# Causal mask of the query-major score maxima: diagonal units that hold several heads move from a PE mask matmul to a VectorE add-and-max in steps 2 to 7

A Trainium2 kernel in raw Bass, reviewed for correctness before it was run.

## The reference

~~~python
import numpy as np
import jax
import jax.numpy as jnp
def _softmax(x, axis=-1):
    return jax.nn.softmax(x, axis=axis)
def _gelu(x):
    return jax.nn.gelu(x, approximate=True)
def _silu(x):
    return jax.nn.silu(x)
def _sigmoid(x):
    return jax.nn.sigmoid(x)
def _layernorm(x, axis=-1, eps=1e-05):
    m = jnp.mean(x, axis=axis, keepdims=True)
    v = jnp.var(x, axis=axis, keepdims=True)
    return (x - m) / jnp.sqrt(v + eps)
def _scatter_add(tgt, idx, src, axis=0):
    return tgt.at[idx].add(src)
def _segment_sum(src, seg, n):
    return jax.ops.segment_sum(src, seg, n)
kernel_name = 'mk_hybrid_d1_jaxref_r8_02cb15'
def setup_inputs(seed: int=0):
    np.random.seed(seed)
    _w = jnp.asarray
    def _L0_attn_a_setup():
        import jax, jax.numpy as jnp
        import numpy as np
        E = 256
        H = 16
        D = E // H
        B = 4
        N = 256
        key = jax.random.key(seed)
        ks = jax.random.split(key, 5)
        scale_qkv = 1.0 / np.sqrt(E)
        scale_fc = 1.0 / np.sqrt(E)
        return {'x': jax.random.normal(ks[0], (B, N, E), dtype=jnp.float32), 'w_qkv': jax.random.uniform(ks[1], (E, E + 2 * D), jnp.float32, -scale_qkv, scale_qkv), 'b_qkv': jax.random.uniform(ks[2], (E + 2 * D,), jnp.float32, -scale_qkv, scale_qkv), 'w_fc': jax.random.uniform(ks[3], (E, E), jnp.float32, -scale_fc, scale_fc), 'b_fc': jax.random.uniform(ks[4], (E,), jnp.float32, -scale_fc, scale_fc)}
    _L0_attn_a_in = _L0_attn_a_setup()
    def _L0_attn_b_setup():
        import jax, jax.numpy as jnp
        import numpy as np
        D_MODEL = 256
        N_HEADS = 16
        HEAD_DIM = D_MODEL // N_HEADS
        B, T = (2, 256)
        def _alibi_bias(n_heads: int, seq_len: int) -> jnp.ndarray:
            exponents = jnp.arange(1, n_heads + 1, dtype=jnp.float32)
            slopes = 0.5 ** (exponents * 8.0 / n_heads)
            pos = jnp.arange(seq_len, dtype=jnp.float32)
            rel = pos[None, :] - pos[:, None]
            bias = slopes[:, None, None] * rel[None]
            causal = pos[None, :] <= pos[:, None]
            return jnp.where(causal[None], bias, -jnp.inf)
        key = jax.random.key(seed)
        ks = jax.random.split(key, 5)
        s = 1.0 / np.sqrt(D_MODEL)
        x = jax.random.normal(ks[0], (B, T, D_MODEL), dtype=jnp.float32)
        Wq = jax.random.uniform(ks[1], (D_MODEL, D_MODEL), jnp.float32, -s, s)
        Wk = jax.random.uniform(ks[2], (D_MODEL, D_MODEL), jnp.float32, -s, s)
        Wv = jax.random.uniform(ks[3], (D_MODEL, D_MODEL), jnp.float32, -s, s)
        Wo = jax.random.uniform(ks[4], (D_MODEL, D_MODEL), jnp.float32, -s, s)
        return {'x': x, 'Wq': Wq, 'Wk': Wk, 'Wv': Wv, 'Wo': Wo}
    _L0_attn_b_in = _L0_attn_b_setup()
    def _L0_ffn_setup():
        import jax, jax.numpy as jnp
        import numpy as np
        B, S, D = (2, 256, 256)
        E = 8
        TOPK = 2
        H_SHARED = 1024
        H_ROUTED = 128
        STD = 0.02
        key = jax.random.key(seed)
        ks = jax.random.split(key, 7)
        return {'x': jax.random.normal(ks[0], (B, S, D), jnp.float32), 'w12': jax.random.normal(ks[1], (E, 2 * H_ROUTED, D), jnp.float32) * STD, 'w3': jax.random.normal(ks[2], (E, D, H_ROUTED), jnp.float32) * STD, 'router_w': jax.random.normal(ks[3], (E, D), jnp.float32) * STD, 'expert_bias': jnp.zeros((E,), jnp.float32), 'sw1': jax.random.normal(ks[4], (H_SHARED, D), jnp.float32) * STD, 'sw2': jax.random.normal(ks[5], (H_SHARED, D), jnp.float32) * STD, 'sw3': jax.random.normal(ks[6], (D, H_SHARED), jnp.float32) * STD}
    _L0_ffn_in = _L0_ffn_setup()
    _d = {'L0_attn_a_x': _L0_attn_a_in['x'], 'L0_attn_a_w_qkv': _L0_attn_a_in['w_qkv'], 'L0_attn_a_b_qkv': _L0_attn_a_in['b_qkv'], 'L0_attn_a_w_fc': _L0_attn_a_in['w_fc'], 'L0_attn_a_b_fc': _L0_attn_a_in['b_fc'], 'L0_attn_b_Wq': _L0_attn_b_in['Wq'], 'L0_attn_b_Wk': _L0_attn_b_in['Wk'], 'L0_attn_b_Wv': _L0_attn_b_in['Wv'], 'L0_attn_b_Wo': _L0_attn_b_in['Wo'], 'L0_ffn_w12': _L0_ffn_in['w12'], 'L0_ffn_w3': _L0_ffn_in['w3'], 'L0_ffn_router_w': _L0_ffn_in['router_w'], 'L0_ffn_expert_bias': _L0_ffn_in['expert_bias'], 'L0_ffn_sw1': _L0_ffn_in['sw1'], 'L0_ffn_sw2': _L0_ffn_in['sw2'], 'L0_ffn_sw3': _L0_ffn_in['sw3']}
    _x0 = _d['L0_attn_a_x']
    _d['L0_attn_a_x'] = jax.random.normal(jax.random.fold_in(jax.random.key(seed), 1), (2, 1024, 256), dtype=_x0.dtype)
    del _x0
    return _d
def reference(L0_attn_a_x, L0_attn_a_w_qkv, L0_attn_a_b_qkv, L0_attn_a_w_fc, L0_attn_a_b_fc, L0_attn_b_Wq, L0_attn_b_Wk, L0_attn_b_Wv, L0_attn_b_Wo, L0_ffn_w12, L0_ffn_w3, L0_ffn_router_w, L0_ffn_expert_bias, L0_ffn_sw1, L0_ffn_sw2, L0_ffn_sw3):
    def _L0_attn_a_ref(x, w_qkv, b_qkv, w_fc, b_fc):
        import jax, jax.numpy as jnp
        import numpy as np
        E = 256
        H = 16
        D = E // H
        B = 4
        N = 256
        b, n, _ = x.shape
        qkv = x @ w_qkv + b_qkv
        q = qkv[..., :E].reshape(b, n, H, D)
        k = qkv[..., E:E + D]
        v = qkv[..., E + D:]
        scores = jnp.einsum('bnhd,bmd->bhnm', q, k) / jnp.sqrt(jnp.float32(D))
        causal = jnp.triu(jnp.ones((n, n), dtype=bool), k=1)
        scores = jnp.where(causal, -jnp.inf, scores)
        attn = jax.nn.softmax(scores, axis=-1)
        out = jnp.einsum('bhnm,bmd->bnhd', attn, v)
        out = out.reshape(b, n, E)
        return out @ w_fc + b_fc
    def _L0_attn_b_ref(x, Wq, Wk, Wv, Wo):
        import jax, jax.numpy as jnp
        import numpy as np
        D_MODEL = 256
        N_HEADS = 16
        HEAD_DIM = D_MODEL // N_HEADS
        B, T = (2, 256)
        def _alibi_bias(n_heads: int, seq_len: int) -> jnp.ndarray:
            exponents = jnp.arange(1, n_heads + 1, dtype=jnp.float32)
            slopes = 0.5 ** (exponents * 8.0 / n_heads)
            pos = jnp.arange(seq_len, dtype=jnp.float32)
            rel = pos[None, :] - pos[:, None]
            bias = slopes[:, None, None] * rel[None]
            causal = pos[None, :] <= pos[:, None]
            return jnp.where(causal[None], bias, -jnp.inf)
        Bsz, Tlen, _ = x.shape
        H, D = (N_HEADS, HEAD_DIM)
        def split_heads(t):
            return t.reshape(Bsz, Tlen, H, D).transpose(0, 2, 1, 3)
        q = split_heads(x @ Wq.T)
        k = split_heads(x @ Wk.T)
        v = split_heads(x @ Wv.T)
        scale = jnp.sqrt(jnp.float32(D))
        scores = jnp.einsum('bhqd,bhkd->bhqk', q, k) / scale
        scores = scores + _alibi_bias(H, Tlen)[None]
        attn = jax.nn.softmax(scores, axis=-1)
        out = jnp.einsum('bhqk,bhkd->bhqd', attn, v)
        out = out.transpose(0, 2, 1, 3).reshape(Bsz, Tlen, H * D)
        return out @ Wo.T
    def _L0_ffn_ref(x, w12, w3, router_w, expert_bias, sw1, sw2, sw3):
        import jax, jax.numpy as jnp
        import numpy as np
        B, S, D = (2, 256, 256)
        E = 8
        TOPK = 2
        H_SHARED = 1024
        H_ROUTED = 128
        STD = 0.02
        b, s, d = x.shape
        g = x @ sw1.T
        u = x @ sw2.T
        shared_out = jax.nn.silu(g) * u @ sw3.T
        scores = jax.nn.sigmoid(x @ router_w.T)
        selection_scores = scores + expert_bias
        _, top_idx = jax.lax.top_k(selection_scores, TOPK)
        top_scores = jnp.take_along_axis(scores, top_idx, axis=-1)
        top_scores = top_scores / (top_scores.sum(-1, keepdims=True) + 1e-09)
        flat_x = x.reshape(-1, d)
        T = flat_x.shape[0]
        flat_idx = top_idx.reshape(T, TOPK)
        flat_sc = top_scores.reshape(T, TOPK)
        combine = jnp.zeros((T, E), x.dtype).at[jnp.arange(T)[:, None], flat_idx].add(flat_sc)
        h12 = jnp.einsum('td,ehd->teh', flat_x, w12)
        h1, h2 = jnp.split(h12, 2, axis=-1)
        h = jax.nn.silu(h1) * h2
        out_e = jnp.einsum('teh,edh->ted', h, w3)
        routed_out = jnp.einsum('ted,te->td', out_e, combine).reshape(b, s, d)
        return shared_out + routed_out
    x = L0_attn_a_x
    x = x + _L0_attn_a_ref(_layernorm(x, axis=-1), L0_attn_a_w_qkv, L0_attn_a_b_qkv, L0_attn_a_w_fc, L0_attn_a_b_fc)
    x = x + _L0_ffn_ref(_layernorm(x, axis=-1), L0_ffn_w12, L0_ffn_w3, L0_ffn_router_w, L0_ffn_expert_bias, L0_ffn_sw1, L0_ffn_sw2, L0_ffn_sw3)
    x = x + _L0_attn_b_ref(_layernorm(x, axis=-1), L0_attn_b_Wq, L0_attn_b_Wk, L0_attn_b_Wv, L0_attn_b_Wo)
    x = x + _L0_ffn_ref(_layernorm(x, axis=-1), L0_ffn_w12, L0_ffn_w3, L0_ffn_router_w, L0_ffn_expert_bias, L0_ffn_sw1, L0_ffn_sw2, L0_ffn_sw3)
    return x
_drawn_inputs = setup_inputs
def setup_inputs(seed=0):
    import zlib
    import numpy as np
    out = dict(_drawn_inputs(seed))
    spreads = {'L0_ffn_expert_bias': (0.0, 0.392)}
    factors = {'L0_ffn_w12': 3.013, 'L0_ffn_w3': 2.742, 'L0_ffn_router_w': 4.367}
    for name, (base, spread) in spreads.items():
        noise = np.random.default_rng([zlib.crc32(name.encode()), seed]).standard_normal(out[name].shape)
        drawn = base * np.exp(spread * noise) if base else spread * noise
        out[name] = jnp.asarray(drawn.astype(out[name].dtype))
    for name, factor in factors.items():
        out[name] = (out[name] * factor).astype(out[name].dtype)
    return out
~~~

## The kernel before

This version passed the check below.

Parts that the change does not touch are left out, as marked.

~~~python
from contextlib import ExitStack
import numpy as np
import concourse.bass as bass
from concourse import mybir
F32 = mybir.dt.float32
F32R = mybir.dt.float32r
BF16 = mybir.dt.bfloat16
U16 = mybir.dt.uint16
U32 = mybir.dt.uint32
ACT = mybir.ActivationFunctionType
ALU = mybir.AluOpType
AX = mybir.AxisListType
NB, N, E = 2, 1024, 256
H, D = 16, 16
P = 128
T = NB * N
TT = T // P
CH = 512
NCH = T // CH
TC = CH // P
KE = E // P
G = H // 4
STEPS = NB * G
QT = N // P
HALF = QT // 2
NEXP = 8
SHARED = 8
UNITS = SHARED + NEXP
FS = SHARED * NCH
RING = 4
SPAIRS = (2 * T // P + NEXP) // 2
SLOTS = 2 * SPAIRS * P
GBUFS = 8
PLACE = (3, 0, 1, 2)
RPAIRS = 4
POOL_EXPERTS = 6
LATE = 2 * SHARED - RING
ITEMS = [(u, 0) for u in range(3)] + [(u, 1) for u in range(3)] + [(u, c) for u in range(3, SHARED) for c in (0, 1)] + \
        [(u, c) for u in range(SHARED) for c in (2, 3)]
OPENING = 3
RANK_AT, FIND_AT = 6, 13
ROUTE_BEHIND = {3: (0,), 4: (1,), 5: (2,), 6: (4, 5), 7: (6,), 13: (7,), 14: (8,), 15: (9,)}
FIND_BEHIND = {8: (0, 1, 2), 9: (3,), 10: (4,), 11: (5,), 12: (6,), 13: (7,)}
FIND = 10
UNIT_IN_ROUTED = 4
EXPERT_BEHIND = {12: 6, 14: 7}
COMBINE_BEHIND = [{18: 3, 19: 3, 20: 3, 21: 1, 22: 3, 23: 3, 24: 1, 25: 1, 26: 1, 27: 3, 28: 3, 29: 3, 30: 3, 31: 1},
                  {**{e: 3 for e in range(18, 28)}, 28: 2}]
STATS_BEHIND = {21: 0, 24: 1}
NORMAL_BEHIND = {25: 0, 26: 1}
TURNED = {27: 0, 28: 1}
ROOTS_BEHIND = 18
WIDTH = 3 * E
ROUTE = 2 * TT + 32
EPS = 1e-5
NEG = -1e30
LEAST = -3e38
ROWS = 96
ALIBI = 6
GATES = 16
FAR = -32768.0
GROUPS = [(0, 3), (3, 2), (5, 1)]
LOAD_BEHIND = [1, 9, 17]
SBANKS = 3
KM_BANKS = (0, 1, 2)
SU_BANKS = (3, 6, 7)
def score_units():
    units = []
    for qt in range(QT):
        if qt >= HALF:
            units += [(qt, 0, j, 1, CH, False) for j in range(4)]
        width = P * (qt % HALF + 1)
        share = min(4, CH // width)
        units += [(qt, qt // HALF, j, share, width, True) for j in range(0, 4, share)]
    return units
SU = score_units()
def by_matmul(u):
    _, _, _, share, _, diagonal = SU[u]
    return diagonal and share > 1
NSU = len(SU) + 1
FIRST_HALF = sum(qt < HALF for qt, *_ in SU)
FIRST_BLOCKS = [((0, 0),), ((1, 0), (3, 0)), ((2, 0),),
                ((0, 1),), ((1, 1),), ((4, 1),), ((2, 1),), ((5, 1), (7, 1)), ((6, 1),), ((3, 1),)]
LATER_BLOCKS = [((0, 0),), ((0, 1),), ((1, 0), (3, 0)), ((4, 1),), ((2, 0), (6, 1)), ((1, 1),), ((5, 1), (7, 1)), ((2, 1),), ((3, 1),)]
HALF_BLOCKS = 3
HALF_PIECES = 4 * HALF_BLOCKS
FIRST_PIECES = 4 * len(FIRST_BLOCKS)
RING_OF_BLOCKS = 4
def blocks(s):
    return LATER_BLOCKS if s else FIRST_BLOCKS
def spans(s, q):
    found, at = [], 0
    for kt, part in blocks(s)[q]:
        lo, hi = max(CH * part, P * kt), CH * (part + 1)
        found.append((kt, part, lo, hi, at))
        at += hi - lo
    return found
def width_of(s, q):
    return sum(hi - lo for _, _, lo, hi, _ in spans(s, q))
def diagonals(s, q):
    return [at for kt, _, lo, _, at in spans(s, q) if lo == P * kt]
def masked_blocks(s):
    return [q for q in range(len(blocks(s))) if diagonals(s, q)]
def last_of(s, part):
    return max((q, i) for q, block in enumerate(blocks(s)) for i, (_, a) in enumerate(block) if a == part)
def block_base(S):
    return len(LATER_BLOCKS) * S + (len(FIRST_BLOCKS) - len(LATER_BLOCKS)) * len(range(0, S, STEPS))
def piece_base(S):
    return 4 * block_base(S)
def place_of_block(i):
    return next((s, i - block_base(s)) for s in reversed(range(STEPS)) if i >= block_base(s))
def unit_base(S):
    return NSU * S - len(range(0, S, STEPS))
ADDED = [u for u in range(len(SU)) if SU[u][5] and not by_matmul(u)]
def added_before(S, u):
    at = ADDED.index(u) - 2
    if at >= 0:
        return unit_base(S) + ADDED[at] + 1
    return unit_base(S - 1) + ADDED[at] + 1 if S else 0
def units_behind_pieces(l, lead):
    work = [np.array([width_of(s, n // 4) + P for n in range(4 * len(blocks(s)))], float) for s in range(STEPS)]
    at = np.concatenate([s + np.cumsum(w) / w.sum() for s, w in enumerate(work)])
    cost = np.array([share * width + P for _, _, _, share, width, _ in SU] + [4 * CH], float)
    through = np.cumsum(cost) / cost.sum()
    behind = [[] for _ in at]
    left = range(BEFORE_PIECES[l], len(SU))
    for i, u in enumerate(left):
        behind[(SECOND_AT[l] - 1) * i // len(left)].append((0, u))
    behind[SECOND_AT[l]] += [(1, 0), (0, NSU - 1)]
    for i in range(AHEAD[l]):
        behind[SECOND_AT[l] + (HALF_PIECES - SECOND_AT[l]) * i // AHEAD[l]].append((1, 1 + i))
    n = HALF_PIECES
    for u in range(1 + AHEAD[l], NSU):
        t = at[SECOND_AT[l]] + (SECOND_BY - at[SECOND_AT[l]]) * (u - AHEAD[l]) / (NSU - 1 - AHEAD[l])
        while at[n] < t - 1e-9:
            n += 1
        behind[n].append((1, u))
    for s in range(2, STEPS):
        for u, t in enumerate(s - 1 - lead + through):
            while at[n] < t - 1e-9 or u > 1 and n < FIRST_PIECES - 1:
                n += 1
            behind[n].append((s, u))
    return behind
BEFORE_PIECES = (20, 31)
SECOND_AT = (HALF_PIECES - 1, 7)
SECOND_BY = 0.98
AHEAD = (8, 8)
UNITS_BEHIND = [units_behind_pieces(l, 0.2) for l in range(2)]
FC_BEHIND = {10 + 3 * t: t for t in range(QT)}
PV_LAG = 2
PV_BEHIND = 1
INVERT_AT, DIVIDE_BEHIND = (6, 27), (2, 4)
QKV = [[("kv", 0), ("q", 0), ("q", 1)],
       [("q", 0), ("q", 1), ("k", 0), ("k", 1), ("v", 0), ("v", 1)]]
SPLIT = [3, 4]
PBUFS = 6
QKV_ORDER = [[(c, m) for c in range(NCH) for m in range(3)],
             [(c, m) for c in range(NCH) for m in range(6)]]
TURN_BEHIND = {(1, 3): 2, (1, 5): 3}
UNITS_BEHIND_GROUP = {(2, 0): (0, 2), (2, 1): (2, 4), (2, 2): (4, 6), (2, 3): (6, 9), (2, 4): (9, 11), (2, 5): (11, 13),
                      (3, 0): (13, 16), (3, 1): (16, 19), (3, 2): (19, 22), (3, 3): (22, 25), (3, 4): (25, 28), (3, 5): (28, 31)}
FIRST_BEHIND = (2, 5)
def qkv_index(l, c, m):
    return (l and NCH * len(QKV[0])) + QKV_ORDER[l].index((c, m))
PART_KINDS = [QKV[l][m][0] for l in range(2) for _ in range(NCH) for m in range(SPLIT[l])]
def part_slot(y, part):
# ... lines 167 to 179 left out
def wait(eng, sem, count):
    if not isinstance(count, int) or count > 0:
        eng.wait_ge(sem, count)
def split_product(pe, out, terms):
# ... lines 184 to 188 left out
def program(nc, x, w_a, b_a, fc_a, b_fc, w_b, fc_b, w_units, router, ebias, iota, consts, slopes, krows, out):
# ... lines 190 to 194 left out
    q_parts = [nc.dram_tensor(f"q_parts{l}", (NB, 3, D, H, N), BF16).ap() for l in range(2)]
    inverses = nc.dram_tensor("inverses", (2 * STEPS, 2, 4, CH), F32).ap()
    k_parts = [nc.dram_tensor(f"k_parts{l}", (NB, 3, D, (1, H)[l], N), BF16).ap() for l in range(2)]
    rows = nc.dram_tensor("rows", (T, E), F32).ap()
    outs = nc.dram_tensor("outs", (SLOTS, E), F32).ap()
    rows_v = rows.rearrange("(t p) e -> p t e", p=P)
    outs_v = outs.rearrange("(i a p) e -> i p a e", a=2, p=P)
    with ExitStack() as ctx:
        def sb(name, shape, dt):
            return ctx.enter_context(nc.sbuf_tensor(name, shape, dt))
        def sem(name):
            return ctx.enter_context(nc.semaphore(name))
# ... lines 207 to 213 left out
        cst = sb("cst", [P, 8, P], F32)
        later_keys = cst[:, 0:4, :].rearrange("p a m -> p (a m)")
        ident, before_it, all_ones = cst[:, 4, :], cst[:, 6, :], cst[:, 7, :]
        cstb = sb("cstb", [P, 3, P], BF16)
# ... lines 218 to 226 left out
        columns, own_row = steps_in[:, NEXP + TT + 2 * SPAIRS:-1], steps_in[:, -1:]
        share = sb("share", [P, 2, TT], F32)
        posf = sb("posf", [P, 2, TT], F32)
        pos = sb("pos", [P, 2, TT], U32)
# ... lines 231 to 247 left out
        ctx.enter_context(nc.sbuf_tensor("arena", [P, base[-1] - nc.sbuf_base], mybir.dt.uint8))
# ... lines 249 to 267 left out
        idf, ssum = (nc.alloc_sbuf_tensor_at(n, shape, F32, offset=at + 5632 + 256 * m)
                     for m, (n, shape) in enumerate((("idf", [P, TT, 2]), ("ssum", [P, 4, TT]))))
        unread = [nc.alloc_sbuf_tensor_at(f"unread{n}", [P, CH], F32, offset=base[1] + (28 + 2 * n) * kb) for n in range(2)]
        few = nc.alloc_sbuf_tensor_at("few", [P, 6, NEXP], F32, offset=at + 6144)
        qs, ks = region(2, [(f"{n}s", [P, SBANKS, 4, N], BF16) for n in "qk"])
# ... lines 273 to 294 left out
        st_ps = [ctx.enter_context(nc.psum_tensor(f"st_ps{n}", [P, N], F32)) for n in range(2)]
        o_ps = ctx.enter_context(nc.psum_tensor("o_ps", [P, N], F32))
        su_ps = [ctx.enter_context(nc.psum_tensor(f"su_ps{n}", [P, CH], F32)) for n in range(2)]
# ... lines 298 to 325 left out
        half_in, first_in, turned_half, half_taken = [sem("half_in0"), sem("half_in1")], sem("first_in"), sem("turned_half"), sem("half_taken")
        su_ready, su_used, mc_done, nm_step, nm_done = (sem(n) for n in ("su_ready", "su_used", "mc_done", "nm_step", "nm_done"))
        st_ready, p_ready, pv_done, ou_done, inv_done, ot_done = (
            sem(n) for n in ("st_ready", "p_ready", "pv_done", "ou_done", "inv_done", "ot_done"))
# ... lines 330 to 351 left out
        def maxima_count(l, s, half):
            S = step_no(l, s)
# ... lines 354 to 390 left out
        def _(sp):
# ... lines 392 to 478 left out
            def attention(l):
# ... lines 480 to 508 left out
                for s in range(STEPS):
                    S = step_no(l, s)
# ... lines 511 to 526 left out
                S = step_no(l, STEPS - 1)
# ... lines 528 to 574 left out
        def _(pool):
            pool.memset(mhalf[:, :], -0.5).then_inc(ones_set, 1)
            pool.memset(zero[:, :], 0.0).then_inc(ones_set, 1)
            def rstds(p, first=0, end=NCH):
                for c in range(first, end):
                    t = slice(TC * c, TC * c + TC)
                    pool.wait_ge(ln_aggr, TT * p + TC * (c + 1))
                    pool.tensor_scalar(ve[:, t], mv[:, t, 1], EPS, None, ALU.add).then_inc(ln_var, 1)
                    pool.wait_ge(ln_var, NCH * p + c + 1)
                    pool.tensor_tensor(rstd[:, t], ve[:, t], mhalf[:, :], ALU.pow).then_inc(ln_rstd, 1)
# ... lines 585 to 592 left out
            def mask_exponentials(l, s):
                S = step_no(l, s)
                for i, q in enumerate(masked_blocks(s)):
# ... lines 596 to 610 left out
                    elif s and i in DIVIDE_BEHIND:
                        divide(l, s - 1, DIVIDE_BEHIND.index(i))
            def last_step(l, i):
                if i == 0:
# ... lines 615 to 623 left out
            def divide(l, s, part):
# ... lines 625 to 627 left out
                pool.wait_ge(inv_in, 64 * (2 * step_no(l, s) + part + 1))
                own = ot[:, g // 2, n0:n0 + CH]
                if g % 2 == 0:
                    pool.tensor_tensor(own, ou[:, half], inv[:, 0, half], ALU.mult).then_inc(ot_done, 1)
                else:
                    n = 2 * ((STEPS // 2 - 1) * l + s // 2) + part
                    pool.tensor_tensor(ou[:, half], ou[:, half], inv[:, 1, half], ALU.mult).then_inc(spread_done, 1)
                    pool.wait_ge(spread_done, n + 1)
                    pool.tensor_tensor(own, own, ou[:, half], ALU.add).then_inc(ot_done, 1)
            def add_bias(first, end):
                pool.wait_ge(wfc_in, 32)
                for t in range(first, end):
                    pool.wait_ge(xn_done, t + 1)
                    pool.tensor_tensor(xs[:, t, :], xs[:, t, :], bias_fc[:, :], ALU.add).then_inc(bias_added, 1)
            def split_weights(n, hi, lo, m):
                if n:
# ... lines 644 to 713 left out
        def _(pe):
            def transpose_chunk(p, c):
# ... lines 716 to 720 left out
                for k in range(KE):
                    out_b, before = tr_bank(p, c, k)
                    if before is not None:
                        pe.wait_ge(xtl_done, KE * NCH * p + before + 1)
                    for t in range(TC):
# ... lines 726 to 770 left out
                                            yb[0:32, c % 2, P * t:P * t + P], ident[0:32, 0:32])
                    last.then_inc(vt_done, 1)
            def qkv_b():
                pe.wait_ge(w_split, 6)
                pe.wait_ge(h_done, FS)
                for c, m in QKV_ORDER[1]:
                    if c >= 2 and m == 0:
                        pe.wait_ge(xtl_done, KE * (2 * NCH + c + 1))
                    qkv_group(1, c, m)
                    if (c, m) in TURN_BEHIND:
                        transpose_chunk(2, TURN_BEHIND[c, m])
                    for u in range(*UNITS_BEHIND_GROUP.get((c, m), (0, 0))):
                        query_major(1, 0, u)
                    if (c, m) == FIRST_BEHIND:
                        transpose_half(1, 0)
            def key_stack(l, s):
                return (lambda j: ks[:, s // G, 0, :]) if l == 0 else (lambda j: ks[:, s % SBANKS, j, :])
            def query_major(l, s, u):
                qt, half, j0, share, width, _ = SU[u]
                n = unit_base(step_no(l, s)) + u
                if s and u == 0:
                    pe.wait_ge(stk_in[s % SBANKS], stk_count(l, s))
                    if l == 0 and s == G:
                        pe.wait_ge(keys_in[1], 16 * (len(GROUPS) + 1))
                if s == 0 and u in (0, FIRST_HALF):
                    pe.wait_ge(half_in[u // FIRST_HALF], 16 * (2 * len(GROUPS) * (l + 1) + l))
                if s == 0 and u == 0:
                    pe.wait_ge(keys_in[0], 16 * (l + 1))
                    if l:
                        pe.wait_ge(xtl_done, KE * (2 * NCH + NCH))
                if l == 0 and s == 0 and u in (1, 2):
                    pe.wait_ge(rest_done, split_index(0, NCH - 1, u) + 1)
                out_b = bank[SU_BANKS[n % len(SU_BANKS)]]
                wait(pe, su_used, n - len(SU_BANKS) + 1)
                rows = ROWS + l * ALIBI
                for a in range(share):
                    c0 = a * width
                    last = pe.matmul(out_b[:, c0:c0 + width], query_columns(s, slice(0, rows), j0 + a, P * qt, P * qt + P),
                                     key_stack(l, s)(j0 + a)[0:rows, CH * half:CH * half + width],
                                     start=True, stop=not by_matmul(u))
                    if by_matmul(u):
                        last = pe.matmul(out_b[:, c0 + width - P:c0 + width], identb, mask_q, start=False, stop=True)
                last.then_inc(su_ready, 1)
            def transpose_half(l, half):
                S = step_no(l, 0)
                if half:
                    pe.wait_ge(mc_done, S + 1)
                else:
                    pe.wait_ge(su_used, unit_base(S) + FIRST_HALF)
                if l == 0 and half == 0:
                    pe.wait_ge(vc_done, NCH)
                if l and half == 0:
                    pe.wait_ge(xtl_done, KE * (2 * NCH + NCH))
                pe.transpose(bank[4 + half][0:16, 0:P], mab[:, 1, half, :, :].rearrange("p j t -> p (j t)"), ident).then_inc(turned_half, 1)
            def transpose_maxima(l, s):
                S = step_no(l, s)
                n = unit_base(S) + NSU - 1
                pe.wait_ge(mc_done, S + 1)
                pe.wait_ge(su_used, n - len(SU_BANKS) + 1)
                pe.transpose(bank[SU_BANKS[n % len(SU_BANKS)]][0:32, 0:P], mc[:, S % 2, :, :].rearrange("p j t -> p (j t)"), ident).then_inc(su_ready, 1)
            def key_major(l, s, q, j):
                n = piece_base(step_no(l, s)) + 4 * q + j
                if s == 0 and q == 0 and j == 0:
                    pe.wait_ge(first_in, 16 * 3 * (l + 1))
                if j == 0 and q == 0 and gated_step(l, s):
                    pe.wait_ge(gates_in, 32)
                if j == 0 and q == (0 if s else HALF_BLOCKS):
                    pe.wait_ge(max_in[s % SBANKS], max_count(l, s))
                wait(pe, p_ready, n - len(KM_BANKS) + 1)
                rows = ROWS + l * ALIBI + 3 + gated_step(l, s) * GATES
                out_b = bank[KM_BANKS[n % len(KM_BANKS)]]
                for kt, part, lo, hi, at in spans(s, q):
                    diagonal = lo == P * kt and not masks_after(l, s)
                    last = pe.matmul(out_b[:, at:at + hi - lo], key_stack(l, s)(j)[0:rows, P * kt:P * kt + P],
                                     query_columns(s, slice(0, rows), j, lo, hi), start=True, stop=not diagonal)
                    if diagonal:
                        last = pe.matmul(out_b[:, at:at + P], identb, mask_k, start=False, stop=True)
                last.then_inc(st_ready, 1)
            def values(l, s, q):
                S = step_no(l, s)
# ... lines 851 to 861 left out
            def attention(l):
# ... lines 863 to 870 left out
                for n in range(piece_base(STEPS)):
# ... lines 872 to 876 left out
                    key_major(l, s, q, j)
                    if j == PV_BEHIND and i >= PV_LAG and i not in [*range(HALF_BLOCKS, HALF_BLOCKS + PV_LAG),
                                                                    *range(len(FIRST_BLOCKS), len(FIRST_BLOCKS) + PV_LAG)]:
                        values(l, *place_of_block(i - PV_LAG))
                    for ahead, u in UNITS_BEHIND[l][n]:
                        if u < len(SU):
                            query_major(l, ahead, u)
                        elif ahead:
# ... lines 885 to 891 left out
            def output_projection(l, tt):
                n, t = divmod(TT * l + tt, 2)
                if tt == 0:
                    pe.wait_ge(wfc_in, 16 * (l + 2))
                    pe.wait_ge(su_used, unit_base(STEPS * (l + 1)))
                if tt in (0, QT, QT + HALF):
                    pe.wait_ge(ot_done, 2 * STEPS * l + {0: 2 * G, QT: 2 * STEPS - 1, QT + HALF: 2 * STEPS}[tt])
# ... lines 899 to 966 left out
            def down(f, e):
# ... lines 968 to 979 left out
                for t in range(TC):
# ... lines 981 to 984 left out
                    for n, (left, right) in enumerate(terms):
                        last = pe.matmul(out_b, left, right, start=u == 0 and n == 0 and t % 2 == 0,
                                         stop=u == SHARED - 1 and n == 2, skip_group_check=True)
                    if f and e == FS - 1 and t == 1:
                        last.then_inc(half_down, 1)
                last.then_inc(down_done, 1)
            def count_ranks(f):
                pe.wait_ge(rt_step, ROUTE * f + 2 * TT + 5)
                pe.wait_ge(h_done, FS * f + RANK_AT)
                taken = chosen[:, :, :].rearrange("p e t -> p (e t)")
                pe.matmul(rank_bank[:, 0:TT * NEXP], before_it, taken, start=True, stop=True)
                pe.matmul(rank_bank[:, TT * NEXP:2 * TT * NEXP], all_ones, taken, start=True, stop=True).then_inc(rank_done, 1)
            def find_sources(f):
                pe.wait_ge(find_step, FIND * f + FIND - 1)
# ... lines 999 to 1096 left out
        def _(act):
# ... lines 1098 to 1102 left out
            def qkv(l):
# ... lines 1104 to 1106 left out
                for c, m in QKV_ORDER[l]:
# ... lines 1108 to 1121 left out
                    else:
                        y = split_index(l, c, m)
                        bias = {"bias": bias_a[:, m:m + 1]} if l == 0 else {}
                        wait(act, parts_out[y % PBUFS], 16 * (y // PBUFS))
                        act.activation(hml[:, y % PBUFS, part_slot(y, 0), :], src, ACT.Identity, **bias).then_inc(high_done, 1)
                        if kind == "kv":
                            wait(act, vt_done, c - 1)
                            act.activation(yb[0:32, c % 2, :], src[0:32, :], ACT.Identity, bias=bias_a[0:32, m:m + 1]).then_inc(kv_copied, 1)
                            if c + 1 < NCH:
                                x_hi(0, c + 1)
# ... lines 1132 to 1155 left out
            def attention(l):
# ... lines 1157 to 1160 left out
                for s in range(STEPS):
                    S = step_no(l, s)
# ... lines 1163 to 1282 left out
        def _(dve):
# ... lines 1284 to 1310 left out
            def split(l, c, m):
                y = split_index(l, c, m)
                src, high = qkv_bank(qkv_index(l, c, m)), hml[:, y % PBUFS, part_slot(y, 0), :]
                dve.wait_ge(high_done, y + 1)
                if l == 0 and m == 0:
                    dve.wait_ge(kv_copied, c + 1)
                wait(dve, parts_done, y - 1)
                if l == 0:
                    dve.scalar_tensor_tensor(yr[:, y % 2, :], src, bias_a[:, m:m + 1], high, ALU.add, ALU.subtract).then_inc(rest_done, 1)
                else:
                    dve.tensor_tensor(yr[:, y % 2, :], src, high, ALU.subtract).then_inc(rest_done, 1)
            def take_values(c):
                n = qkv_index(0, c, 0)
                dve.wait_ge(vt_done, c + 1)
                src = bank[4 + n % 4][:, 0:32 * TC].rearrange("p (t m) -> p t m", m=32)[:, :, D:32]
                dve.tensor_copy(vp[:, TC * c:TC * c + TC, 0, 0:D], src)
                dve.tensor_copy(vp[:, TC * c:TC * c + TC, 4, D:32], src).then_inc(vc_done, 1)
            def qkv_a():
                stats(0, 0)
# ... lines 1330 to 1366 left out
                split(1, 1, 1)
                split(1, 1, 2)
                normalise(2, 3)
                split(1, 1, 3)
                lows(2, 2)
                lows(2, 3)
                split(1, 2, 0)
                maxima(1, 0, 0, 2)
                split(1, 2, 1)
                maxima(1, 0, 2, 4)
                split(1, 2, 2)
                maxima(1, 0, 4, 6)
                split(1, 2, 3)
                maxima(1, 0, 6, FIRST_HALF + 1)
                half_parts(1, 0)
                maxima(1, 0, FIRST_HALF + 1, 14)
                split(1, 3, 0)
                maxima(1, 0, 14, 17)
                split(1, 3, 1)
                maxima(1, 0, 17, 20)
                split(1, 3, 2)
                maxima(1, 0, 20, 23)
                split(1, 3, 3)
                maxima(1, 0, 23, NSU - 1)
            def maxima(l, s, first, end):
                for u in range(first, end):
                    maximum(l, s, u)
            def maximum(l, s, u):
                qt, half, j0, share, width, diagonal = SU[u]
                S = step_no(l, s)
                n = unit_base(S) + u
                dve.wait_ge(su_ready, n + 1)
                if s == 0 and qt < HALF:
                    to = mab[:, 1, 0, j0:j0 + share, qt]
                elif qt < HALF:
                    to = mc[:, S % 2, j0:j0 + share, qt]
                else:
                    to = mab[:, S % 2, half, j0:j0 + share, qt - HALF]
                src = bank[SU_BANKS[n % len(SU_BANKS)]][:, 0:share * width]
                if diagonal and not by_matmul(u):
                    wait(dve, su_used, added_before(S, u))
                    dve.tensor_tensor_reduce(unread[ADDED.index(u) % 2][:, 0:width], src, later_keys[:, CH - width:CH], 1.0, LEAST, ALU.add, ALU.max, to).then_inc(su_used, 1)
                else:
                    dve.tensor_reduce(to, src.rearrange("p (j k) -> p j k", j=share), AX.X, ALU.max).then_inc(su_used, 1)
            def negative_parts(src, rows, a, taken, count, done):
                dve.tensor_scalar(nmx[rows, a, 0, :], src, -1.0, None, ALU.mult).then_inc(nm_step, 1)
                dve.wait_ge(nm_step, 2 * done - 1)
                dve.scalar_tensor_tensor(nmr[rows, :], src, -1.0, nmx[rows, a, 0, :], ALU.mult, ALU.subtract).then_inc(taken, 1)
                dve.wait_ge(taken, count)
                dve.tensor_copy(nmx[rows, a, 1, :], nmr[rows, :]).then_inc(nm_step, 1)
                dve.wait_ge(nm_step, 2 * done)
                dve.tensor_tensor(nmx[rows, a, 2, :], nmr[rows, :], nmx[rows, a, 1, :], ALU.subtract).then_inc(nm_done, 1)
            def half_parts(l, half):
                S = step_no(l, 0)
                if half:
                    dve.wait_ge(su_used, unit_base(S) + NSU - 1)
                    dve.tensor_tensor(mab[:, 1, 1, :, :], mab[:, 0, 0, :, :], mab[:, 0, 1, :, :], ALU.max).then_inc(mc_done, 1)
                    maximum(l, 1, 0)
                dve.wait_ge(turned_half, 2 * l + half + 1)
                negative_parts(bank[4 + half][0:16, 0:P], slice(0, 16), half, half_taken, 2 * l + half + 1, maxima_count(l, 0, half))
            def maxima_parts(l, s):
                S = step_no(l, s)
                n = unit_base(S) + NSU - 1
                a = S % 2
                dve.wait_ge(su_used, n)
                dve.tensor_tensor(mc[:, a, :, HALF:QT], mab[:, a, 0, :, :], mab[:, a, 1, :, :], ALU.max).then_inc(mc_done, 1)
                dve.wait_ge(su_ready, n + 1)
                negative_parts(bank[SU_BANKS[n % len(SU_BANKS)]][0:32, 0:P], slice(0, 32), a, su_used, n + 1, maxima_count(l, s, 0))
            def invert(S, part):
                dve.wait_ge(sums_in, 16 * (2 * S + part + 1))
                dve.reciprocal(sums[:, 1, part, :], sums[:, 0, part, :]).then_inc(inv_done, 1)
            def divide_last(l, part):
                n0 = N * (NB - 1) + CH * part
                half = slice(CH * part, CH * part + CH)
                S = step_no(l, STEPS - 1)
                dve.wait_ge(inv_in, 64 * (2 * S + part + 1))
                dve.wait_ge(ot_done, 2 * S)
                own = ot[:, G // 2 - 1, n0:n0 + CH]
                dve.tensor_tensor(ou[:, half], ou[:, half], inv[:, 1, half], ALU.mult).then_inc(odd_done, 1)
                dve.wait_ge(odd_done, 2 * l + part + 1)
                dve.tensor_tensor(own, own, ou[:, half], ALU.add).then_inc(ot_done, 1)
            def attention(l):
                if l == 0:
# ... lines 1450 to 1463 left out
            def add_projection(l, q):
# ... lines 1465 to 1468 left out
                pair = xs[:, 2 * q:2 * q + 2, :].rearrange("p t e -> p (t e)")
                dve.tensor_tensor(pair, bank[6 + n % 2], pair, ALU.add).then_inc(fc_added, 1)
            def between(l):
                p = 2 * l + 1
# ... lines 1473 to 1501 left out
            def route(f, stage):
# ... lines 1503 to 1510 left out
                if stage == 0:
                    dve.wait_ge(router_in, 32)
                    dve.wait_ge(rt_used, f + 1)
                    dve.tensor_tensor(sel[:, :, :], sc[:, :, :], each(ebb[:, :]), ALU.add).then_inc(rt_step, 1)
                    dve.wait_ge(rt_step, done + 1)
                    for t in range(TT):
                        dve.max(top[:, t, :], sel[:, t, :]).then_inc(rt_step, 1)
                if stage == 1:
                    dve.wait_ge(rt_step, done + 1 + TT)
# ... lines 1520 to 1522 left out
                if stage == 2:
# ... lines 1524 to 1528 left out
                    dve.wait_ge(rt_step, done + 3)
                    dve.tensor_tensor(by_token(chosen[:, :, :]), eq0[:, :, :], eq1[:, :, :], ALU.add).then_inc(rt_step, 1)
                done += 4
                if stage == 3:
# ... lines 1533 to 1535 left out
                if stage == 4:
                    dve.wait_ge(rank_used, f + 1)
                    dve.tensor_tensor_scan(cum[:, :, :].rearrange("p e t -> p (e t)"), all_ones, filled[:, :, :].rearrange("p e t -> p (e t)"),
                                           0.0, ALU.mult, ALU.add).then_inc(rt_step, 1)
                    dve.tensor_reduce(few[:, 0, :], filled[:, :, :], AX.X, ALU.add).then_inc(rt_step, 1)
                    dve.wait_ge(rt_step, done + 3)
                    dve.tensor_tensor(over[:, :, :], few[:, 0, :].unsqueeze(2).to_broadcast([P, NEXP, TT]),
# ... lines 1543 to 1545 left out
                if stage == 5:
                    dve.wait_ge(rt_step, done)
                    dve.tensor_reduce(few[:, 2, :], over[:, :, :], AX.X, ALU.add).then_inc(rt_step, 1)
                    dve.tensor_tensor(cum[:, :, :], cum[:, :, :], filled[:, :, :], ALU.subtract).then_inc(rt_step, 1)
                    dve.wait_ge(rt_step, done + 2)
                    dve.tensor_tensor_scan(few[:, 3, :], all_ones[:, 0:NEXP], few[:, 2, :], 0.0, ALU.mult, ALU.add).then_inc(rt_step, 1)
                    dve.tensor_tensor(cum[:, :, :], cum[:, :, :], rank[:, :, :], ALU.add).then_inc(rt_step, 1)
                    dve.wait_ge(rt_step, done + 4)
                    dve.tensor_tensor(few[:, 4, :], few[:, 3, :], few[:, 2, :], ALU.subtract).then_inc(rt_step, 1)
                    dve.wait_ge(rt_step, done + 5)
                    dve.scalar_tensor_tensor(few[:, 5, :], few[:, 4, :], float(P), few[:, 1, :], ALU.mult, ALU.subtract).then_inc(rt_step, 1)
                    dve.wait_ge(rt_step, done + 6)
                    dve.tensor_tensor(cum[:, :, :], cum[:, :, :], few[:, 5, :].unsqueeze(2).to_broadcast([P, NEXP, TT]), ALU.add).then_inc(rt_step, 1)
                done += 7
                if stage == 6:
# ... lines 1561 to 1563 left out
                    dve.wait_ge(rt_step, done + 2)
                    dve.tensor_reduce(posf[:, 0, :], sel[:, :, :], AX.X, ALU.add).then_inc(rt_step, 1)
                    dve.tensor_reduce(posf[:, 1, :], top[:, :, :], AX.X, ALU.add).then_inc(rt_step, 1)
                    dve.wait_ge(rt_step, done + 4)
                    dve.tensor_copy(pos[:, :, :], posf[:, :, :]).then_inc(pos_done, 1)
                done += 4
                if stage == 7:
                    dve.tensor_tensor(eq0[:, :, :], eq0[:, :, :], sc[:, :, :], ALU.mult).then_inc(rt_step, 1)
                    dve.tensor_tensor(eq1[:, :, :], eq1[:, :, :], sc[:, :, :], ALU.mult).then_inc(rt_step, 1)
                    dve.wait_ge(rt_step, done + 2)
                    dve.tensor_reduce(ssum[:, 0, :], eq0[:, :, :], AX.X, ALU.add).then_inc(rt_step, 1)
                    dve.tensor_reduce(ssum[:, 1, :], eq1[:, :, :], AX.X, ALU.add).then_inc(rt_step, 1)
                done += 4
                if stage == 8:
                    dve.tensor_tensor(tail[:, :, :], tile_nos.unsqueeze(2).to_broadcast([P, 2 * SPAIRS, NEXP]),
                                      few[:, 3, :].unsqueeze(1).to_broadcast([P, 2 * SPAIRS, NEXP]), ALU.is_ge).then_inc(rt_step, 1)
                    dve.wait_ge(rt_step, done + 1)
                    dve.tensor_reduce(owner[:, 0, :], tail[:, :, :], AX.X, ALU.add).then_inc(rt_step, 1)
                    dve.wait_ge(rt_step, done + 2)
                    dve.tensor_scalar(owner[:, 1, :], owner[:, 0, :], float(NEXP - 1), float(WIDTH), ALU.min, ALU.mult).then_inc(rt_step, 1)
# ... lines 1584 to 1586 left out
                if stage == 9:
                    dve.wait_ge(rt_step, done)
                    dve.tensor_tensor(ssum[:, 2, :], ssum[:, 0, :], ssum[:, 1, :], ALU.add).then_inc(rt_step, 1)
                    dve.wait_ge(rt_step, done + 1)
                    dve.tensor_scalar(ssum[:, 3, :], ssum[:, 2, :], 1e-9, None, ALU.add).then_inc(rt_step, 1)
                    dve.wait_ge(rt_step, done + 2)
                    dve.reciprocal(ssum[:, 2, :], ssum[:, 3, :]).then_inc(rt_step, 1)
                    dve.wait_ge(rt_step, done + 3)
                    dve.tensor_tensor(share[:, :, :], ssum[:, 0:2, :], ssum[:, 2, :].unsqueeze(1).to_broadcast([P, 2, TT]), ALU.mult).then_inc(rt_step, 1)
            def hidden(f, e):
                s = FS * f + e
# ... lines 1598 to 1606 left out
            def find(f, stage):
# ... lines 1608 to 1621 left out
                if stage in (2, 3, 5, 6):
# ... lines 1623 to 1627 left out
                    dve.tensor_tensor(in_tile[:, own, :], columns.unsqueeze(1).to_broadcast(part),
                                      low[:, own].unsqueeze(2).to_broadcast(part), ALU.is_equal).then_inc(find_step, 1)
                if stage == 4:
                    dve.wait_ge(find_step, done + 4)
# ... lines 1632 to 1637 left out
                if stage == 7:
# ... lines 1639 to 1641 left out
                    dve.scalar_tensor_tensor(source_f[:, :], found_bank[:, 2 * SPAIRS:4 * SPAIRS], float(P), source_f[:, :],
                                             ALU.mult, ALU.add).then_inc(found_used, 1)
                    dve.wait_ge(found_used, f + 1)
                    dve.tensor_copy(source[:, :], source_f[:, :]).then_inc(source_done, 1)
# ... lines 1646 to 1665 left out
            def add_shared(f, c):
# ... lines 1667 to 1669 left out
                for half in range(2):
# ... lines 1671 to 1675 left out
                    rows = xs[:, t:t + 2, :].rearrange("p t e -> p (t e)")
                    dve.tensor_tensor(rows, bank[4 + 2 * r + half], rows, ALU.add).then_inc(shared_added, 1)
            def combine(f, n):
                t, j = divmod(n, 2)
# ... lines 1680 to 1685 left out
                wait(dve, combined, m)
                dve.scalar_tensor_tensor(xs[:, t, :], back[:, n % GBUFS, :], share[:, j, t:t + 1], xs[:, t, :], ALU.mult, ALU.add).then_inc(combined, 1)
            def routed(f):
                def rows_low(i):
# ... lines 1690 to 1769 left out
def kernel(**inputs):
# ... lines 1771 to 1802 left out
    args = [nc.dram_tensor(k, v.shape, mybir.dt.from_np(v.dtype), kind="ExternalInput").ap() for k, v in arrays.items()]
    args.append(nc.dram_tensor("out_dram", (NB, N, E), F32, kind="ExternalOutput").ap())
# ... lines 1805 to 1808 left out
~~~

## The change

The query-major pass takes the row maximum of causal scores, and diagonal units that hold two or four heads had their mask added by an extra PE matmul per head. From step 2 of each layer the change drops those matmuls and lets VectorE add `later_keys` and take the maximum in one `tensor_tensor_reduce` per head, as it already did for single-head units. The scratch outputs `unread` keep alternating by a turn number that now counts over all steps, because steps no longer have the same number of such units. This takes work off the tensor engine in the steady part of attention.

~~~diff
--- before.py
+++ after.py
@@ -73,11 +73,11 @@
         share = min(4, CH // width)
         units += [(qt, qt // HALF, j, share, width, True) for j in range(0, 4, share)]
     return units
 SU = score_units()
-def by_matmul(u):
+def by_matmul(s, u):
     _, _, _, share, _, diagonal = SU[u]
-    return diagonal and share > 1
+    return diagonal and share > 1 and s < 2
 NSU = len(SU) + 1
 FIRST_HALF = sum(qt < HALF for qt, *_ in SU)
 FIRST_BLOCKS = [((0, 0),), ((1, 0), (3, 0)), ((2, 0),),
                 ((0, 1),), ((1, 1),), ((4, 1),), ((2, 1),), ((5, 1), (7, 1)), ((6, 1),), ((3, 1),)]
@@ -110,14 +110,16 @@
 def place_of_block(i):
     return next((s, i - block_base(s)) for s in reversed(range(STEPS)) if i >= block_base(s))
 def unit_base(S):
     return NSU * S - len(range(0, S, STEPS))
-ADDED = [u for u in range(len(SU)) if SU[u][5] and not by_matmul(u)]
+ADDED = [[u for u in range(len(SU)) if SU[u][5] and not by_matmul(s, u)] for s in range(STEPS)]
+def added_units(S):
+    return [(n, u) for n in range(S + 1) for u in ADDED[n % STEPS]]
+def added_turn(S, u):
+    return added_units(S).index((S, u))
 def added_before(S, u):
-    at = ADDED.index(u) - 2
-    if at >= 0:
-        return unit_base(S) + ADDED[at] + 1
-    return unit_base(S - 1) + ADDED[at] + 1 if S else 0
+    at = added_turn(S, u) - 2
+    return unit_base(added_units(S)[at][0]) + added_units(S)[at][1] + 1 if at >= 0 else 0
 def units_behind_pieces(l, lead):
     work = [np.array([width_of(s, n // 4) + P for n in range(4 * len(blocks(s)))], float) for s in range(STEPS)]
     at = np.concatenate([s + np.cumsum(w) / w.sum() for s, w in enumerate(work)])
     cost = np.array([share * width + P for _, _, _, share, width, _ in SU] + [4 * CH], float)
@@ -806,10 +808,10 @@
                 for a in range(share):
                     c0 = a * width
                     last = pe.matmul(out_b[:, c0:c0 + width], query_columns(s, slice(0, rows), j0 + a, P * qt, P * qt + P),
                                      key_stack(l, s)(j0 + a)[0:rows, CH * half:CH * half + width],
-                                     start=True, stop=not by_matmul(u))
-                    if by_matmul(u):
+                                     start=True, stop=not by_matmul(s, u))
+                    if by_matmul(s, u):
                         last = pe.matmul(out_b[:, c0 + width - P:c0 + width], identb, mask_q, start=False, stop=True)
                 last.then_inc(su_ready, 1)
             def transpose_half(l, half):
                 S = step_no(l, 0)
@@ -1402,11 +1404,15 @@
                     to = mc[:, S % 2, j0:j0 + share, qt]
                 else:
                     to = mab[:, S % 2, half, j0:j0 + share, qt - HALF]
                 src = bank[SU_BANKS[n % len(SU_BANKS)]][:, 0:share * width]
-                if diagonal and not by_matmul(u):
+                if diagonal and not by_matmul(s, u):
                     wait(dve, su_used, added_before(S, u))
-                    dve.tensor_tensor_reduce(unread[ADDED.index(u) % 2][:, 0:width], src, later_keys[:, CH - width:CH], 1.0, LEAST, ALU.add, ALU.max, to).then_inc(su_used, 1)
+                    for a in range(share):
+                        own = slice(a * width, a * width + width)
+                        last = dve.tensor_tensor_reduce(unread[added_turn(S, u) % 2][:, own], src[:, own], later_keys[:, CH - width:CH],
+                                                        1.0, LEAST, ALU.add, ALU.max, to[:, a:a + 1])
+                    last.then_inc(su_used, 1)
                 else:
                     dve.tensor_reduce(to, src.rearrange("p (j k) -> p j k", j=share), AX.X, ALU.max).then_inc(su_used, 1)
             def negative_parts(src, rows, a, taken, count, done):
                 dve.tensor_scalar(nmx[rows, a, 0, :], src, -1.0, None, ALU.mult).then_inc(nm_step, 1)
~~~

## The check

The check is the build for the chip, then a run in the instruction-level simulator with its race detector on. The run must end, and the outputs must be finite and agree with the reference within bounds. The ways it can end:

A. it passes
B. a data race: two accesses to the same memory (SBUF, PSUM or DRAM) that nothing orders, a PSUM bank conflict among them
C. a semaphore race: a wait that different increments can meet, or an increment or clear that is not ordered with a wait and can change what the wait sees
D. deadlock or hang: instructions wait on each other for ever, whether the build finds the cycle, the simulator stops, or the run times out
E. NaN or inf turns up in an output or on the way
F. wrong values: finite, but they differ from the reference by more than the check allows
G. a read of memory that was never written or still holds another tile's data, or an access out of bounds
H. the build refuses the kernel: no space, an operand or instruction that the hardware rules do not allow, or a check of the builder such as low-precision accumulation
I. the chip stops the program with an error

## The review, before the run

**Unit counts.** `SU` has 38 units, so `NSU` is 39.
- Diagonal units with `share` 1 are u = 3..10, 26..29 and 34..37, which is 16. These form `ADDED[0]` and `ADDED[1]`.
- For s >= 2, u = 0, 1, 2, 15, 20 and 21 join them, which makes 22.
- Both counts are even, so buffer parity is preserved. Layer 1 starts at turn 2·16 + 6·22 = 164, again on `unread[0]`.

**Scratch reuse (WAW on `unread`).** `added_before` returns the `su_used` count that proves turn − 2 done.
- S=2, u=0 is turn 32. Turn 30 is (1, 36), so the wait is 38+36+1 = 75, and the unit's own number is 77.
- S=2, u=2 is turn 34. It waits for (2, 0), which is 78, and its own number is 79.
- S=8, u=3 is turn 164. It waits for (7, 36), which is 272+36+1 = 309, and `unit_base(8)` is 311.
- Each wait names the previous user of the same buffer. Each is met by earlier increments in DVE program order, so DVE cannot block on itself.
- Within a unit the slices `a * width` are disjoint and end at `share * width` = 512 = `CH`, so nothing leaves the buffer. Nobody reads `unread`.

**One increment per unit.** Only the last reduction of a unit carries `last.then_inc(su_used, 1)`, so `su_used` still rises by one per unit. `unit_base` and every wait on `su_used` stay right.
- The earlier reductions of the unit have no increment of their own. This is the place that deserves the least trust.
- VectorE is a strict FIFO by the Trainium skill's TensorE page, and the last reduction follows them.
- The passing version already relies on this in `take_values`, where the first `tensor_copy` into `vp` is covered by the second one's `vc_done`.
- PE's `wait(pe, su_used, n - len(SU_BANKS) + 1)` therefore still protects the PSUM bank.
- `dve.wait_ge(su_used, n)` in `maxima_parts` still covers every write to `mc` and `mab`.

**PE side.** With `by_matmul(s, u)` false, each head's matmul has `start=True, stop=True` on its own columns. A later head's start clears written-bits of the bank, but no accumulation follows, and the Trainium skill's PSUM page says bits are cleared, not data. All 512 columns are written before `su_ready`. PE, DVE and `ADDED` use the same predicate, and `n % STEPS` recovers s from the global step.

**Mask layout.** `later_keys[:, CH - width:CH]` takes the last `width` columns. Widths 384 and 512 already need zeros in the leading blocks and the triangle in the last one. Widths 128 and 256 are suffixes of that and put the triangle on the last 128 columns, where `mask_q` used to go. The slice restarts per head because each head has its own call.

**Outputs and shapes.** `to` is [P, share] and `to[:, a:a + 1]` is [P, 1], the shape the single-head call already used. Heads write different elements of `mc` or `mab`. Reuse of `mc[:, S % 2]` is still ordered by the `su_ready` wait in the `maxima_parts` of the last step that used it.

**Operands.** There is one PSUM input and one SBUF input, so the limit of one PSUM tensor holds and there is no pair of SBUF inputs in different quadrants. This is the instruction form already in use.

**Numerics.** Unmasked scores gain exact zero either way. Masked ones fall near −1e30, above `LEAST` and below any real score. The maxima should be unchanged, so routing and softmax do not move.

**Deadlock.** The order of PE and DVE instructions and all cross-engine counts are unchanged.

**Residual.** A caller of `by_matmul(u)` or a use of flat `ADDED` in the unshown lines would break the build. Every visible use is updated.

Chances: A 91%, B 3%, C 1%, D 1%, E 1%, F 1%, G 0.5%, H 1%, I 0.5%.

Forecast: A

## The result

The version passed the check. It also gave the right result on a Trainium2 chip.

## Why

The run passed, and the chip gave the right result. No variant was run, so each slip below is reasoned from the code and marked "not run".

**Scratch reuse.** Two `unread` buffers take turns, and `wait(dve, su_used, added_before(S, u))` makes each unit wait for the one two turns earlier.
- Steps 0 and 1 have 16 such units each, and steps 2 to 7 have 22.
- Turn 32 is (2, 0). Its wait is for turn 30, (1, 36), which is 38 + 36 + 1 = 75.
- Turn 33 is (2, 1), waiting for (1, 37) at 76. Turn 34 is (2, 2), waiting for (2, 0) at 77 + 0 + 1 = 78.
- In layer 1, (8, 3) is turn 164 and waits for (7, 36) at 309, while its own number is 311 + 3 = 314.

Each wait names the last user of the same buffer, and each is below the unit's own number, so VectorE never waits on its own future.

`added_turn` counts over all steps, so this would hold even with an odd count in a step. A buffer choice restarted in each step would also work here, because 16 and 22 are both even. With an odd count, two neighbouring units would share a buffer while the wait named another (not run).

**Heads inside a unit.** No wait stands between the two or four reductions of a unit. None is needed: `own = slice(a * width, a * width + width)` gives each head its own columns of `unread`, ending at 512, and `to[:, a:a + 1]` gives each its own result. If the old `[:, 0:width]` had stayed as the scratch output, the heads would overwrite one another with no wait ordering them (not run).

**One increment per unit.** `last.then_inc(su_used, 1)` stands after the loop. Every count built on `unit_base` takes one increment per unit, among them PE's `wait(pe, su_used, n - len(SU_BANKS) + 1)`. An increment inside the loop would raise `su_used` by four for u = 0, so PE could overwrite a score bank before it was read (not run).

The race detector accepted the earlier heads, which carry no increment, as covered by the last one behind them on the same engine. `take_values` in the passing version already had this form: two copies, with only the second carrying `vc_done`.

**Mask placement.** `later_keys[:, CH - width:CH]` was already used at widths 384 and 512, where the last 128 columns hold the diagonal block. Widths 128 and 256 take shorter suffixes that end in the same block. The removed matmul wrote its mask to `c0 + width - P:c0 + width`, the same columns of each head. One call over the whole unit would need the mask repeated per head, and would give one maximum for all its heads, where `to` needs one for each.

**Both engines agree.** PE and VectorE both test `by_matmul(s, u)`, and `ADDED` is built from it. If PE had kept the test without `s`, the mask would be added twice, which leaves the maxima alone (not run). If only VectorE had kept it, the multi-head diagonal units of steps 2 to 7 would have no mask at all, and their maxima would include later keys (not run).

**Not settled.** The contents of `later_keys` are not printed, so the mask argument rests on its earlier use and on the passing values. The pass does not say how much slack the bounds had, nor whether the change saves time.

## On a chip

A simulator pass leaves open whether the results of a unit's earlier heads have landed when the increment of its last head arrives; the Trainium skill's VectorE page counts an op with an accumulator output as two instructions and warns that program order alone does not make a same-engine read safe. The chip run gave the right result, which supports this order but does not prove it for every timing.

## The review in hindsight

The forecast was right. What decided it was working the waits out with numbers where the per-step count changes, at S=2 and S=8, together with the check that "`su_used` still rises by one per unit". Those two places carried most of the risk.

Two steps lean on weaker ground than they need. "Both counts are even, so buffer parity is preserved" is true but proves little, because `added_turn` alternates over all steps whatever the counts are.

"VectorE is a strict FIFO" gives the order of start, and does not by itself say that an earlier head's writes have landed when the last head's increment arrives. The `take_values` precedent, which the review also names, is the better support.

## What to carry to other kernels

When a condition becomes dependent on the step, recount every structure indexed by it: list positions, buffer turns and the wait values computed from them, with numbers at the step where the count changes and at the layer boundary. When one instruction becomes a loop, check that the semaphore still rises by the amount the waits assume, that the loop's outputs are disjoint where no wait separates them, and what shows that the earlier iterations have landed when the last one's increment arrives. Check too that producer and consumer test the same condition with the same arguments.
